# A change to a kernel

A Trainium2 kernel in raw Bass. Each change is traced through the code before it is run; then its result is given, and at the end why.

## The inputs

From the reference program:

~~~python
kernel_name = 'mk_gps_d2_gnn_r16_9e2c30'
~~~

The reference program's inputs, by name, type and shape:

~~~text
x: float32 [3125, 256]
src: int32 [100000]
dst: int32 [100000]
L0_gnn_Wq: float32 [2, 256, 256]
L0_gnn_Wk: float32 [2, 256, 256]
L0_gnn_Wv: float32 [2, 256, 256]
L0_gnn_Wo: float32 [2, 256, 256]
L0_gnn_ln_g: float32 [2, 256]
L0_gnn_ln_b: float32 [2, 256]
L0_gnn_w1: float32 [256, 1024]
L0_gnn_b1: float32 [1024]
L0_gnn_w2: float32 [1024, 256]
L0_gnn_b2: float32 [256]
L0_mix_w_qkv: float32 [768, 256, 5]
L0_mix_bn_gamma: float32 [768]
L0_mix_bn_beta: float32 [768]
L0_mix_w_dw: float32 [768, 1, 5]
L0_mix_w_pw: float32 [768, 32, 1]
L0_mix_w_res: float32 [256, 512, 1]
L0_mix_b_res: float32 [256]
L0_ffn_attention_mask: float32 [8, 1, 1, 256]
L0_ffn_wr: float32 [256, 1]
L0_ffn_br: float32 [1]
L0_ffn_w1: float32 [256, 1024]
L0_ffn_b1: float32 [1024]
L0_ffn_w2: float32 [1024, 256]
L0_ffn_b2: float32 [256]
L1_gnn_W: float32 [256, 256]
L1_mix_Wq: float32 [4, 256, 256]
L1_mix_Wk: float32 [4, 256, 256]
L1_mix_Wv: float32 [4, 256, 256]
L1_mix_Wo: float32 [4, 256, 256]
L1_mix_bo: float32 [4, 256]
L1_mix_ln1_g: float32 [4, 256]
L1_mix_ln1_b: float32 [4, 256]
L1_mix_W1: float32 [4, 256, 1024]
L1_mix_b1: float32 [4, 1024]
L1_mix_W2: float32 [4, 1024, 256]
L1_mix_b2: float32 [4, 256]
L1_mix_ln2_g: float32 [4, 256]
L1_mix_ln2_b: float32 [4, 256]
L1_ffn_W_gat: float32 [256, 16]
L1_ffn_att_src: float32 [4, 4]
L1_ffn_att_dst: float32 [4, 4]
L1_ffn_b_gat: float32 [16]
L1_ffn_ln_gamma: float32 [16]
L1_ffn_ln_beta: float32 [16]
L1_ffn_W1: float32 [4, 256, 512]
L1_ffn_b1: float32 [4, 512]
L1_ffn_W2: float32 [4, 512, 256]
L1_ffn_b2: float32 [4, 256]
L1_ffn_edge_index: int32 [2, 65536]
~~~

## The kernel

This version passes the check below. Parts that the changes do not touch are left out, as marked.

~~~python
from contextlib import ExitStack, contextmanager
import math
import numpy as np
import concourse.bass as bass
from concourse import mybir
F32 = mybir.dt.float32
I32 = mybir.dt.int32
BF16 = mybir.dt.bfloat16
ALU = mybir.AluOpType
ACT = mybir.ActivationFunctionType
AX = mybir.AxisListType.X
N, D, E = 3125, 256, 100000
P = 125
# ... lines 14 to 18 left out
HEADS, DK = 8, 32
# ... lines 20 to 35 left out
INQKV, SOFT, INOUT, INMLP = 14, 16, 10, 23
MIX = 768
E2 = 65536
MAXNORM = float(np.float32(1.0) - np.float32(1e-5))
ATANH_MAX = 0.5 * math.log((1.0 + MAXNORM) / (1.0 - MAXNORM))
class Names:
    pass
class Fetch:
    def __init__(self, nc, name):
        self.sem, self.due = nc.alloc_semaphore("fetched_" + name), 0
# ... lines 46 to 65 left out
def phase(nc, g, *names):
    COUNT[0] += 1
    sems = [nc.alloc_semaphore(f"{n}_{COUNT[0]}") for n in names]
    with nc.Block() as block:
        yield block, dict(zip(names, sems))
    for rested in RESTING:
        nc.release_semaphore(rested)
    RESTING.clear()
    numbers = [sem.num for sem in sems]
    nc.clear_and_free_semaphores(sems)
    RESTING.extend(nc.alloc_semaphore(f"resting_{COUNT[0]}_{n}", num=n) for n in numbers)
# ... lines 77 to 84 left out
def before(eng, sem, t, unit=1, more=0, light=False):
    (eng.wait_ge if light else hold_on(eng))(sem, (t + 1) * unit + more)
def this(eng, sem, t, unit=1, more=0, light=False):
    (eng.wait_ge if light else hold_on(eng))(sem, (t + 2) * unit + more)
def landed(eng, sem, t, unit, light=False):
    (eng.wait_ge if light else hold_on(eng))(sem, (t + 1) * unit)
class Steps:
    def __init__(self, eng, sem, t=None, per=0):
        self.eng, self.sem, self.t, self.per, self.n = eng, sem, t, per, 0
    def __call__(self, ins):
        self.n += 1
        ins.then_inc(self.sem, 1)
        hold(self.eng, self.sem, self.n if self.t is None else self.t * self.per + self.n)
    def end(self):
        assert self.t is None or self.n == self.per, (self.n, self.per)
def col(ap, t, width=1):
    return ap[:, bass.ds(t * width, width)]
def setup(nc, ctx):
    g = Names()
    arena = ctx.enter_context(nc.sbuf_tensor("arena", [128, 39104], F32))
    def view(off, size, parts=128):
        return arena[0:parts, off:off + size]
    g.view = view
# ... lines 108 to 117 left out
    def sb(name, shape, dt=F32):
        return ctx.enter_context(nc.sbuf_tensor(name, shape, dt))
    visit_src, steer = sb("visit_src", [128, NV], I32), sb("steer", [128, 2 * NV], I32)
    visit_rel = sb("visit_rel", [128, NV])
    g.srcv, g.relv = visit_src[:, :], visit_rel[:, :]
    g.pe_steer, g.act_steer, g.wide_steer = steer[0:1, :], steer[32:33, :], steer[64:65, 0:NV]
    g.visit_src, g.visit_rel, g.steer = visit_src, visit_rel, steer
    g.ident = sb("ident", [128, 128])
    g.ident_b = sb("ident_b", [128, 128], BF16)
    g.lane = sb("lane", [128, 1])
    g.own_visit = sb("own_visit", [128, 16])[:, :]
    g.own_head = sb("own_head", [128, HEADS])[:, :]
    g.head_own = sb("head_own", [HEADS, 128])[:, :]
    g.cat = sb("cat", [128, 2 * MIX + 64])
    g.iota = sb("iota", [128, 128])
    g.ones = sb("ones", [128, 128])
    g.unit = sb("unit", [P, NT])
    g.dinv = sb("dinv", [P, NT])
# ... lines 136 to 141 stand in the diff
    g.w2 = sb("w2", [128, 2048])
    g.vec = sb("vec", [128, 64])
    g.brow = sb("brow", [3, 256])
    g.ones_b = sb("ones_b", [3, 128], BF16)[:, :]
    g.stage_ht = sb("stage_ht", [128, 512 + MIX])
    g.stage_all = g.stage_ht[:, 0:512]
    g.stage = g.stage_all[0:P, :]
    g.ht = g.stage_ht[:, 512:512 + MIX]
    g.h1 = sb("h1", [128, 2 * MIX])
    g.o_all = sb("o", [128, MIX])
    g.o = g.o_all[0:P, :]
# ... lines 153 to 164 left out
def constants(nc, g):
    with phase(nc, g, "made", "filled", "step") as (block, s):
        it = g.view(0, 128).bitcast(I32)
        lane_i = g.view(128, 1).bitcast(I32)
        part_i = g.view(129, 2).bitcast(I32)
        part_f = g.view(131, 2)
        head_i = g.view(140, 128, HEADS).bitcast(I32)
        head_f = g.view(270, 128, HEADS)
        @block.gpsimd
        def _(pool):
            nc.gpsimd.iota(it, [[1, 128]], base=0, channel_multiplier=0).then_inc(s["made"], 1)
            nc.gpsimd.iota(lane_i, [[1, 1]], base=0, channel_multiplier=1).then_inc(s["made"], 1)
            nc.gpsimd.memset(g.ident[:, :], 0.0).then_inc(s["made"], 1)
# ... lines 178 to 192 stand in the diff
            V.tensor_scalar(head_i, it[0:HEADS, :], HEADS - 1, None, ALU.bitwise_and)
            step(V.tensor_copy(g.iota[:, :], it))
            V.tensor_copy(part_f, part_i)
            step(V.tensor_copy(head_f, head_i))
            V.tensor_scalar(g.own_visit, g.iota[:, 0:16], part_f[:, 0:1], None, ALU.is_equal)
            V.tensor_scalar(g.own_head, g.iota[:, 0:HEADS], part_f[:, 1:2], None, ALU.is_equal)
            V.tensor_scalar(g.head_own, head_f, g.lane[0:HEADS, :], None, ALU.is_equal)
            dve.wait_ge(s["filled"], 1)
            step(V.tensor_copy(g.ident_b[:, :], g.ident[:, :]))
def plan_visits(nc, g, src, dst, d, x, low, first_weights):
    VC = 8
# ... lines 204 to 245 left out
    with phase(nc, g, "loaded", "iotas", "step", "key_ready", "key_stored", "key_back", "tau_ready", "gathered",
               "made", "turned", "kept", "keys_stored", "keys_back", "stored", "pad_ready", "steer_out", "cast", "linked",
# ... lines 248 to 303 left out
        def _(dve):
            step = Steps(dve, s["step"])
# ... lines 306 to 313 left out
            c3 = cmp.rearrange("p (k t) -> p k t", t=24)
            step(V.tensor_tensor(c3, last.unsqueeze(2).to_broadcast([TP, VC, 24]),
                                 thr.unsqueeze(1).to_broadcast([TP, VC, 24]), ALU.is_ge))
            step(V.tensor_reduce(wl, c3, AX, ALU.add))
# ... lines 318 to 351 left out
            V.scalar_tensor_tensor(inn, df, 1.0, inn, ALU.add, ALU.mult).then_inc(s["made"], 1)
            V.tensor_copy(relb, rel).then_inc(s["cast"], 1)
            for c in range(VC):
                dve.wait_ge(s["turned"], c + 1)
# ... lines 356 to 358 left out
                V.tensor_copy(g.relv[:, out], b[:, 256:256 + VP]).then_inc(s["kept"], 1)
# ... lines 360 to 379 left out
        def _(pe):
# ... lines 381 to 385 left out
            for c in range(VC):
                if c >= 2:
                    pe.wait_ge(s["kept"], c - 1)
# ... lines 389 to 391 left out
                nc.tensor.transpose(bank[:, 256:256 + VP], rel[:, a:b], g.ident[0:VP, 0:VP]).then_inc(s["turned"], 1)
# ... lines 393 to 400 left out
def layernorm(nc, g, x, out, gamma=None, beta=None, side=None, counted=False):
# ... lines 402 to 407 left out
    with phase(nc, g, "step", "counted", "var_ready", "std_ready", "ready", "scaled", "loaded", "side_a", "side_b") as (block, s):
# ... lines 409 to 416 left out
        def _(dve):
            step = Steps(dve, s["step"])
# ... lines 419 to 431 left out
            step(V.reciprocal(rstd, std))
# ... lines 433 to 436 left out
            if gamma is not None:
                dve.wait_ge(s["loaded"], 32)
                for n in range(NT // 5):
                    five = O3[:, 5 * n:5 * n + 5, :]
                    dve.wait_ge(s["scaled"], 5 * n + 5)
# ... lines 442 to 444 left out
            with dve.Fori(0, half // 5) as i:
                for n in range(5):
                    t = i * 5 + n
                    V.tensor_scalar(col(out, t, D), col(x, t, D), col(rstd, t), col(shift, t), ALU.mult,
                                    ALU.add).then_inc(s["scaled"], 1)
        @block.scalar
        def _(act):
            act.wait_ge(s["var_ready"], 1)
            nc.scalar.activation(std, var, ACT.Sqrt, bias=g.eps[0:P, :], scale=1.0 / D).then_inc(s["std_ready"], 1)
# ... lines 454 to 456 left out
            with act.Fori(0, (NT - half) // 5) as i:
                for n in range(5):
                    t = i * 5 + (half + n)
                    nc.scalar.activation(col(out, t, D), col(x, t, D), ACT.Identity, bias=col(shift, t),
                                         scale=col(rstd, t)).then_inc(s["scaled"], 1)
# ... lines 462 to 467 left out
def tile_pass(nc, g, src, nk, outs, loads, finish, scale=None, shift=None, affine=None, hidden=None, bias=False, tables=None,
# ... lines 469 to 485 left out
    with phase(nc, g, "loaded", "staged", "turned", "fetched", "up_a", "up_b", "act_a", "act_b", "down",
               "stored", "written_a", "written_b", "side_a", "side_b", "steered", "step", "bias", "taken") as (block, s):
# ... lines 488 to 490 left out
        def _(sp):
            for dst, dram in loads:
                sp.dma_start(dst, dram, allow_slow_non_contiguous=True).then_inc(s["loaded"], 16)
            if tables:
# ... lines 495 to 498 left out
                def put(t, u):
                    this(sp, s["stored"], t)
                    if also:
                        this(sp, s["taken"], t, more=1)
# ... lines 503 to 516 left out
        def _(act):
# ... lines 518 to 520 left out
            if also:
                act.sem_inc(s["taken"], 2)
            def stage(t, u):
                kw = {} if scale is None else {"scale": col(scale, t)}
                if shift is not None:
                    kw["bias"] = col(shift, t)
                nc.scalar.activation(stage_[u], src[:, bass.ds(t * (row or C), C)], ACT.Copy if shift is None else ACT.Identity,
                                     **kw).then_inc(s["staged"], 1)
            def round_(i, u, ahead):
                t = i * 2 + u
                if ahead:
                    this(act, s["turned"], t)
                    stage(t + 2, u)
                if also:
                    this(act, s["down"], t)
                    if tables:
                        before(act, s["written_b"] if u else s["written_a"], i, 16 * len(tables))
                    also(nc.scalar, t, u).then_inc(s["taken"], 1)
                if hidden:
                    for j in range(nj):
                        if j % half == 0:
                            this(act, s["up_b"] if j else s["up_a"], t)
                            if not j:
                                before(act, s["down"], t)
                        ins = nc.scalar.activation(h1[:, j, :], up(j), hidden[1], bias=home.vec[:, j:j + 1])
# ... lines 546 to 558 left out
        def _(pe):
            pe.sem_inc(s["turned"], 1)
# ... lines 561 to 563 left out
            def turn(t, u):
                this(pe, s["staged"], t)
                for k in range(nk):
                    ins = nc.tensor.transpose(psT_[u][:, k, :], stage_[u][:, k * 128:(k + 1) * 128], g.ident[0:P, 0:P])
                ins.then_inc(s["turned"], 1)
            def round_(t, u, last):
                hT = hT_[u]
                this(pe, s["fetched"], t)
# ... lines 572 to 583 left out
                if also:
                    before(pe, s["taken"], t)
                for wt, ps in outs:
                    for m, left in enumerate(lhs):
                        if hidden and m % half == 0:
                            this(pe, s["act_b"] if m else s["act_a"], t)
                        ins = nc.tensor.matmul(ps[u], left, wt(m), start=(m == 0), stop=(m == len(lhs) - 1 and not bias))
                    if bias and hidden:
                        ins = nc.tensor.matmul(ps[u], g.ones[0:1, 0:P], home.brow[0:1, :], start=False, stop=True)
                    elif bias:
                        this(pe, s["bias"], 0)
# ... lines 595 to 605 left out
        def _(dve):
# ... lines 607 to 609 left out
            def fetch(t, u):
                this(dve, s["turned"], t)
# ... lines 612 to 635 left out
            if bias and not hidden:
                split_bias(nc, g, Steps(dve, s["step"])).then_inc(s["bias"], 2)
# ... lines 638 to 642 left out
    V, (hi, rest, mid) = nc.vector, g.bias_parts
# ... lines 644 to 651 left out
def pair_pass(nc, g, src, H, func, finish, ready, scale=None, shift=None, affine=None, side=None, weave=None,
# ... lines 653 to 672 left out
    with phase(nc, g, "staged", "turned", "fetched", "up", "act", "down", "kept", "side_a", "side_b", "step", "bias") as (block, s):
# ... lines 674 to 676 left out
        def _(act):
            def put(i):
                t, n = pairs[i]
                if i:
                    act.wait_ge(s["turned"], i)
# ... lines 682 to 700 left out
        def _(pe):
            places = Places(weave.sum_pair if weave else None)
            def turn(i):
# ... lines 704 to 709 left out
                ins.then_inc(s["turned"], 1)
            turn(0)
            all_here(pe)
            for i, (t, n) in enumerate(pairs):
# ... lines 714 to 726 left out
                if i:
                    pe.wait_ge(s["kept"], t)
                for u in range(n):
# ... lines 730 to 733 left out
                    if i == 0 and u == 0:
                        pe.wait_ge(s["bias"], 1)
# ... lines 736 to 739 left out
        def _(dve):
            places = Places(weave.add_pair if weave else None)
            all_here(dve)
            def fetch(i):
                n = pairs[i][1]
                dve.wait_ge(s["turned"], i + 1)
# ... lines 746 to 755 left out
            split_bias(nc, g, Steps(dve, s["step"])).then_inc(s["bias"], 1)
            for i, (t, n) in enumerate(pairs):
# ... lines 758 to 761 left out
                for u in range(n):
                    finish(nc.vector, t + u, u, down).then_inc(s["kept"], 1)
                places(n)
                if stats is not None:
                    dve.wait_ge(s["kept"], t + n)
# ... lines 767 to 825 left out
class Ranking:
# ... lines 827 to 837 left out
        self.count, self.first, self.through = (g.view(at + 128 + 64 * n, 64) for n in range(3))
# ... lines 839 to 846 left out
    def counted(self, V, sem, first=0, last=None):
# ... lines 848 to 850 left out
    def counted_by_squares(self, S, made, sem, first):
        apart = [self.marks[n][:, 0:EC // 2].bitcast(BF16) for n in range(2)]
        def near(b):
            S.activation(apart[b % 2], self.key, ACT.Square, bias=self.g.iota[:, b:b + 1], scale=-1.0).then_inc(made, 1)
        near(first)
        for n, b in enumerate(range(first, self.buckets)):
# ... lines 857 to 861 left out
            S.activation(self.oh[b], apart[b % 2], ACT.Relu, bias=1.0, scale=-1.0, accum_out=self.count[:, b:b + 1]).then_inc(sem, 1)
# ... lines 863 to 907 left out
class RankByLow(Ranking):
# ... lines 909 to 918 left out
    def load(self, sp, loaded):
        for raw, row in ((self.raw_d, 1), (self.raw_s, 0)):
            sp.dma_start(raw, self.ei[row].rearrange("(p c) -> p c", p=128)).then_inc(loaded, 16)
# ... lines 922 to 951 left out
class RankByHigh(Ranking):
    def __init__(self, nc, g, d, scatter):
        super().__init__(nc, g, 12800, HIGHS, WINDOWS)
        self.packed, self.places_i = g.places, g.cat[:, EC:2 * EC].bitcast(I32)
        high_i = g.view(38400 - EC, EC).bitcast(I32)
        self.counts, self.summed, self.steps = (nc.alloc_semaphore(f"high_{n}") for n in ("counts", "summed", "steps"))
        with phase(nc, g, "loaded", "tri", "step") as (block, s):
# ... lines 959 to 966 left out
            def _(dve):
                V = nc.vector
                step = Steps(dve, s["step"])
# ... lines 970 to 986 left out
    def add_pair(self, t, place):
        V, q = self.nc.vector, 3 * t + place
        if 2 * q < HIGHS:
            self.counted(V, self.counts, 2 * q, min(2 * q + 2, HIGHS))
        if q == 28:
            V.wait_ge(self.summed, 1)
            self.starts(V, Steps(V, self.steps))
# ... lines 994 to 1021 left out
def big_weights(g, w1, w2):
    H = w1.shape[1]
# ... lines 1024 to 1034 left out
def expert_mlp(nc, g, src, H, func, dst, rows, home, **more):
    down = [g.ps[0:P, 4 + u, 0:D] for u in range(2)]
    tile_pass(nc, g, src, 2, [(mm_weights(home.w2, D), down)], [], copy_into(down, dst, rows), hidden=(H, func), bias=True, home=home,
              **more)
def norm_factor(V, step, out, sumsq_root, limit):
    step(V.tensor_scalar(sumsq_root, sumsq_root, 1e-15, None, ALU.max))
    step(V.reciprocal(out, sumsq_root))
    step(V.tensor_scalar(out, out, limit, 1.0, ALU.mult, ALU.min))
def mix(nc, g, d, xn, x, w_qkv, gamma, beta, w_dw, w_pw, w_res, b_res, scatter, next_weights):
# ... lines 1044 to 1048 left out
    with phase(nc, g, "step", "squared", "summed", "rooted", "ready", "logged") as (block, s):
        scatter.beside(10)(block, s)
        @block.scalar
        def _(act):
# ... lines 1053 to 1056 left out
            nc.scalar.activation(za, n2, ACT.Ln, bias=1.0, scale=1.0)
            nc.scalar.activation(zb, n2, ACT.Ln, bias=1.0, scale=-1.0).then_inc(s["logged"], 1)
        @block.vector
        def _(dve):
            V = nc.vector
            step = Steps(dve, s["step"])
# ... lines 1063 to 1066 left out
            step(V.reciprocal(s1, nq))
# ... lines 1068 to 1075 left out
    made = [[g.ps[:, 2 + 3 * u + m, 0:2 * wide].rearrange("p (j r) -> p j r", r=wide) for m in range(3)] for u in range(2)]
# ... lines 1077 to 1079 left out
    with phase(nc, g, "staged", "turned", "fetched", "made", "kept", "kept_c") as (block, s):
# ... lines 1081 to 1083 left out
        def _(act):
            def put(i):
                t, n = pairs[i]
                if i >= 2:
                    act.wait_ge(s["turned"], i - 1)
                for u in range(n):
                    ins = nc.scalar.activation(stage[i % 2][:, u * D:(u + 1) * D], col(xn, t + u, D), ACT.Copy, scale=col(s1, t + u))
# ... lines 1091 to 1100 left out
        def _(pe):
            def turn(i):
# ... lines 1103 to 1110 left out
                ins.then_inc(s["turned"], 1)
            turn(0)
            g.proj_w.wait(pe)
            for i, (t, n) in enumerate(pairs):
# ... lines 1115 to 1117 left out
                if i >= 2:
                    pe.wait_ge(s["kept"], i - 1)
# ... lines 1120 to 1126 left out
        def _(dve):
            def fetch(i):
                n = pairs[i][1]
                dve.wait_ge(s["turned"], i + 1)
# ... lines 1131 to 1134 left out
            for i, (t, n) in enumerate(pairs):
# ... lines 1136 to 1140 left out
                ins.then_inc(s["kept"], 1)
# ... lines 1142 to 1145 left out
    with phase(nc, g, "loaded", "zeroed", "placed", "step", "means", "squares", "rooted", "ready", "done") as (block, s):
# ... lines 1147 to 1157 left out
        def _(act):
            act.wait_ge(s["means"], 1)
            for j in range(6):
                ins = nc.scalar.activation(g.view(12800, N), H3[:, j, :], ACT.Square, bias=nmean[:, j:j + 1],
# ... lines 1162 to 1164 left out
            nc.scalar.activation(sc, var, ACT.Sqrt, bias=g.eps[:, :], scale=1.0 / N).then_inc(s["rooted"], 1)
            act.wait_ge(s["ready"], 1)
            for j in range(6):
                ins = nc.scalar.activation(H3[:, j, :], H3[:, j, :], ACT.Relu, bias=sh[:, j:j + 1], scale=sc[:, j:j + 1])
# ... lines 1169 to 1171 left out
        def _(dve):
            V = nc.vector
            step = Steps(dve, s["step"])
# ... lines 1175 to 1183 left out
            step(V.reciprocal(sc, sc))
            step(V.tensor_tensor(sc, sc, gb, ALU.mult))
            step(V.tensor_tensor(sh, mean, sc, ALU.mult))
            V.tensor_tensor(sh, bb, sh, ALU.subtract).then_inc(s["ready"], 1)
    FT = g.b2
    psC = [g.ps[0:P, 4 * u:4 * u + 3, :].rearrange("p b n -> p (b n)") for u in range(2)]
    psO = [g.ps[:, 4 * u + 3, 0:4 * P].rearrange("p (k r) -> p k r", r=P) for u in range(2)]
    psF = [g.ps[0:P, 4 * u + 3, 0:D] for u in range(2)]
    with ExitStack() as ctx:
        small = g.cat[0:P, 2 * MIX:2 * MIX + 64]
        cat = [g.cat[0:P, 0:2 * MIX], g.h1[0:P, :]]
        nn = [small[:, 32 * u:32 * u + 12] for u in range(2)]
# ... lines 1196 to 1205 stand in the diff
                if not isinstance(t, int) or t >= 2:
                    this(eng, sem, t - 2)
            def slots(eng, slot):
                slot(0, 0, False, True, True)
                with eng.Fori(0, (NT - 3) // 2) as i:
                    slot(i * 2 + 1, 1, True, True, True)
                    slot(i * 2 + 2, 0, True, True, True)
                slot(NT - 2, 1, True, True, False)
                slot(NT - 1, 0, True, False, False)
            @block.tensor
            def _(pe):
                for q in (s["turned"], s["oturned"], s["made"]):
                    pe.sem_inc(q, 1)
                def turn(t, u):
                    this(pe, s["taken"], t)
                    two_before(pe, s["scaled"], t)
                    for j in range(6):
                        nc.tensor.transpose(psC[u][:, j * 128:(j + 1) * 128], hjT[u][:, j, :], g.ident[:, :])
                    for j in range(6, 12):
                        ins = nc.tensor.matmul(psC[u][:, j * 128:(j + 1) * 128], hjT[u][:, j - 6, :], BD[:, j - 6, :],
                                               start=True, stop=True)
                    ins.then_inc(s["turned"], 1)
                def residual(t, u):
                    this(pe, s["out_ready"], t)
                    two_before(pe, s["kept"], t)
                    for k in range(4):
                        ins = nc.tensor.transpose(psO[u][:, k, :], num[u][:, k * 128:(k + 1) * 128], g.ident[0:P, 0:P])
                    ins.then_inc(s["oturned"], 1)
                    this(pe, s["ofetched"], t)
                    for k in range(4):
                        ins = nc.tensor.matmul(psF[u], oT[u][:, k, :], g.w2[:, k * D:(k + 1) * D], start=(k == 0), stop=(k == 3))
                    ins.then_inc(s["made"], 1)
                def slot(t, u, behind, ahead, ahead2):
                    if behind:
                        residual(t - 1, 1 - u)
                    if ahead2:
                        turn(t + 2, u)
                turn(0, 0)
                turn(1, 1)
                slots(pe, slot)
# ... lines 1246 to 1252 stand in the diff
                    nc.scalar.copy(hjT[u], H3[:, :, bass.ds(t * P, P)]).then_inc(s["taken"], 1)
                def norm(t, u, n, ready, ap, squares):
                    this(act, s[ready], t)
                    nc.scalar.activation(squares, ap, ACT.Square,
                                         accum_out=nn[u][:, 2 * n:2 * n + 1]).then_inc(s[f"sq{n + 1}"], 1)
# ... lines 1258 to 1305 stand in the diff
                    V.tensor_tensor(num[u], num[u], den[u], ALU.mult).then_inc(s["out_ready"], 1)
                def keep(t, u):
                    step = Steps(dve, s["step3"], t, 3)
                    this(dve, s["nn3"], t)
                    norm_factor(V, step, nn[u][:, 8:9], nn[u][:, 5:6], ATANH_MAX)
                    step.end()
# ... lines 1312 to 1321 stand in the diff
    sq = g.b3
    fives = [slice(5 * n * D, 5 * (n + 1) * D) for n in range(NT // 5)]
    with phase(nc, g, "squared", "summed", "rooted", "tanhed", "step", "scaled", "added") as (block, s):
        scatter.beside(20)(block, s)
        @block.sync
        def _(sp):
            g.proj_w.start(sp, next_weights)
            for n, five in enumerate(fives):
                sp.wait_ge(s["added"], n + 1)
                g.x_out.start(sp, [(d.x_kept[:, five], x[:, five])])
        @block.scalar
        def _(act):
# ... lines 1334 to 1339 left out
        def _(dve):
            V = nc.vector
            step = Steps(dve, s["step"])
# ... lines 1343 to 1347 left out
            step(V.reciprocal(zb, nq))
            step(V.tensor_tensor(za, za, zb, ALU.mult))
            for n in range(NT // 5):
                V.tensor_tensor(F3[:, 5 * n:5 * n + 5, :], F3[:, 5 * n:5 * n + 5, :],
                                za[:, 5 * n:5 * n + 5].unsqueeze(2).to_broadcast([P, 5, D]), ALU.mult).then_inc(s["scaled"], 1)
                if n:
                    dve.wait_ge(s["scaled"], n)
                    V.tensor_tensor(x[:, fives[n - 1]], x[:, fives[n - 1]], FT[:, fives[n - 1]], ALU.add).then_inc(s["added"], 1)
            dve.wait_ge(s["scaled"], NT // 5)
            V.tensor_tensor(x[:, fives[-1]], x[:, fives[-1]], FT[:, fives[-1]], ALU.add).then_inc(s["added"], 1)
def vector_phase(nc, g, program):
    with phase(nc, g, "step") as (block, s):
        @block.vector
        def _(dve):
            program(nc.vector, Steps(dve, s["step"]))
def graph_attention_layer(nc, g, d, Wo, gam, bet, upcoming, scatter, first):
# ... lines 1364 to 1387 left out
    def split(V, t, u):
        step = Steps(V, marks["cut"], t, 3)
# ... lines 1390 to 1404 left out
    with phase(nc, g, "step", "counted", "rooted") as (block, s):
# ... lines 1406 to 1418 left out
        def _(dve):
            V = nc.vector
            step = Steps(dve, s["step"])
# ... lines 1422 to 1425 left out
            step(V.reciprocal(z, z))
            V.tensor_tensor(g.agg.rearrange("p (t h c) -> p t h c", t=NT, h=HEADS), S4[:, :, :, 0:DK],
                            z.unsqueeze(3).to_broadcast([P, NT, HEADS, DK]), ALU.mult)
            if first:
                dve.wait_ge(s["rooted"], 1)
                step(V.reciprocal(g.dinv[:, :], g.coef[:, 2 * NT:3 * NT]))
# ... lines 1432 to 1438 left out
    add = add_into(down, g.h, g.unit)
# ... lines 1440 to 1455 left out
def edge_attention(nc, g, d):
# ... lines 1457 to 1471 left out
    cat = g.cat
    oh = [g.o_all[:, 0:GG * P], cat[:, 0:GG * P]]
    xT, top, minus = (cat[:, 500 + EP * n:500 + EP * (n + 1)] for n in range(3))
    link = [cat[:, 884 + 129 * n:884 + 129 * (n + 1)] for n in range(2)]
    conn = [cat[0:HEADS, 1142 + 32 * n:1142 + 32 * (n + 1)] for n in range(2)]
    spread = cat[0:HEADS, 1206:1242]
    ends = cat[:, 1242:1274].rearrange("p (n j) -> p n j", n=2)
    picked_ends = cat[:, 1274:1306].rearrange("p (n j) -> p n j", n=2)
    init = cat[:, 1306:1308]
    best, drop = cat[0:HEADS, 1308:1309], cat[0:HEADS, 1309:1310]
    drops = cat[0:HEADS, 1310:1318]
    first_row = cat[0:P, 1318:1319]
    factor = cat[0:P, 1320:1328]
    zeros = cat[0:P, 1328:1464].bitcast(BF16)
# ... lines 1486 to 1491 left out
    psC = g.ps[0:HEADS, 7, 128:160]
# ... lines 1493 to 1495 left out
    with phase(nc, g, "set", "chain", "one_hot", "picked", "multiplied", "reduced", "turned", "x_kept", "rowed", "ended", "crossed",
# ... lines 1497 to 1525 left out
        def _(dve):
            V = nc.vector
            chain = Steps(dve, s["chain"])
# ... lines 1529 to 1546 left out
            def reduce(k):
                b, at = k // SG, (k % SG) * GG * HEADS
                if b >= 2:
                    dve.wait_ge(s["turned"], b - 1)
# ... lines 1551 to 1576 left out
            def carry(b):
# ... lines 1578 to 1581 left out
                V.tensor_tensor_scan(spread[:, 1:VB + 1], C[:, 0:VB], psC[:, 0:VB], spread[:, 0:1], ALU.add, ALU.max)
                chain(V.tensor_tensor_scan(spread[:, 17:33][:, ::-1], C[:, VB:2 * VB][:, ::-1], psC[:, VB:2 * VB][:, ::-1], -BIG,
# ... lines 1584 to 1596 left out
            def rescale(b):
                _, at = nc.values_load_multi_w_load_instructions(
                    g.pe_steer[:, b * VB * 2:b * VB * 2 + 1], engines=[nc.vector.engine], min_val=0, max_val=(SLOTS - 1) * 512,
                    skip_runtime_bounds_check_because="a bank number masked to SLOTS, times 512")
                dve.wait_ge(s["factors"], b + 1)
                dve.wait_ge(s["summed"], 1 + b * VB)
                if b:
                    dve.wait_ge(s["zeroed"], b * VB)
                bank = flat[0:P, bass.ds(at[0], WIDE - 1)].rearrange("p (h c) -> p h c", c=DK + 1)
                V.tensor_tensor(bank, bank, factor.unsqueeze(2).to_broadcast([P, HEADS, DK + 1]), ALU.mult).then_inc(s["rescaled"], 1)
            one_hot(0)
            for k in range(GROUPS + LAG - 1):
# ... lines 1609 to 1616 left out
                if n == 1 and chained:
                    rescale(b - 1)
# ... lines 1619 to 1631 left out
        def _(pe):
# ... lines 1633 to 1650 left out
            def turn(b):
# ... lines 1652 to 1654 left out
                nc.tensor.transpose(psX, score[b % 2], g.ident[:, :]).then_inc(s["turned"], 1)
            def cross(b):
                pe.wait_ge(s["ended"], b + 1)
                nc.tensor.matmul(psC, g.own_head, ends.rearrange("p n j -> p (n j)"), start=True, stop=True).then_inc(s["crossed"], 1)
# ... lines 1659 to 1669 left out
            def add_up(k, crossing):
                b = k // SG
                _, at = nc.values_load_multi_w_load_instructions(
                    g.pe_steer[:, k * 2 * GG:k * 2 * GG + GG], engines=[nc.tensor.engine], min_val=0, max_val=(SLOTS - 1) * 512,
                    skip_runtime_bounds_check_because="a bank number masked to SLOTS, times 512")
# ... lines 1675 to 1701 left out
        def _(act):
            act.sem_inc(s["evicted"], 2)
            def keep_x(b):
                act.wait_ge(s["turned"], b + 1)
# ... lines 1706 to 1711 left out
            def factors(b):
# ... lines 1713 to 1717 left out
                nc.scalar.activation(factor, psF, ACT.Exp, scale=first_row).then_inc(s["factors"], 1)
            def weights(b):
# ... lines 1720 to 1722 left out
                nc.scalar.activation(weight, psA, ACT.Exp, scale=SCALE).then_inc(s["weights"], 1)
                if b >= 2:
                    act.wait_ge(s["z_kept"], SG * (b - 1))
                nc.scalar.activation(weight_z[b % 2], psA, ACT.Exp, scale=SCALE).then_inc(s["weights_z"], 1)
            def places(k):
                _, bank = nc.values_load_multi_w_load_instructions(
                    g.act_steer[:, k * 2 * GG:k * 2 * GG + GG], engines=[nc.scalar.engine], min_val=0, max_val=(SLOTS - 1) * 512,
                    skip_runtime_bounds_check_because="a bank number masked to SLOTS, times 512")
# ... lines 1731 to 1733 left out
                _, clean = nc.values_load_multi_w_load_instructions(
                    g.pe_steer[:, k * 2 * GG + GG:(k + 1) * 2 * GG], engines=[nc.scalar.engine], min_val=0, max_val=(SLOTS - 1) * 512,
                    skip_runtime_bounds_check_because="a bank number masked to SLOTS, times 512")
# ... lines 1737 to 1788 left out
    marks, through, zeros, tri = take(2 * NT), take(NT), take(NT), take(P)
# ... lines 1790 to 1812 left out
            step = Steps(dve, s["step"])
# ... lines 1814 to 1870 left out
def table_pass(nc, g, d, scatter):
# ... lines 1872 to 1874 left out
    made = [g.ps[0:P, 4 + u, 0:D] for u in range(2)]
# ... lines 1876 to 1882 left out
    with phase(nc, g, "staged", "turned", "fetched", "made", "high", "rest", "mid", "low", "x_out", *[f"written{n}" for n in range(R)]) as (block, s):
# ... lines 1884 to 1897 left out
        def _(act):
            def put(t):
                if t >= 2:
                    act.wait_ge(s["turned"], t - 1)
                nc.scalar.activation(stage[t % 2], col(g.h, t, D), ACT.Copy).then_inc(s["staged"], 1)
# ... lines 1903 to 1907 left out
            for t in range(NT):
# ... lines 1909 to 1913 left out
                nc.scalar.activation(cut(t)[0], made[t % 2], ACT.Copy, scale=col(g.dinv, t)).then_inc(s["high"], 1)
# ... lines 1915 to 1918 left out
        def _(pe):
            def turn(t):
# ... lines 1921 to 1925 left out
                ins.then_inc(s["turned"], 1)
# ... lines 1927 to 1938 left out
        def _(dve):
            V = nc.vector
            def fetch(t):
                dve.wait_ge(s["turned"], t + 1)
# ... lines 1943 to 1963 left out
class Convolution:
    RG = 3
    def __init__(self, nc, g, d, scatter):
# ... lines 1967 to 1973 left out
        self.hot, self.summed, self.added, self.back = (nc.alloc_semaphore(f"conv_{n}") for n in ("hot", "summed", "added", "back"))
# ... lines 1975 to 2027 left out
                step = Steps(dve, s["step"])
# ... lines 2029 to 2070 left out
        _, home = nc.values_load_multi_w_load_instructions(
            g.act_steer[:, k * 2 * GG + GG + 2 * (q % 2):k * 2 * GG + GG + 2 * (q % 2) + 2], engines=[dve.engine], min_val=0,
            max_val=(NT - 1) * D, skip_runtime_bounds_check_because="a window clamped below NT, times 256")
# ... lines 2074 to 2081 left out
def linear_attention(nc, g, a, d, l, conv):
# ... lines 2083 to 2092 left out
    def keep(V, t, u):
        if t:
            V.wait_ge(marks["taken"], t + 2)
# ... lines 2096 to 2107 left out
    tile_pass(nc, g, y, 2, [(lambda c: two[:, c], couple), (mm_weights(wts[2], D), ps[2])], [], keep, affine=aff,
              scale=g.stat[:, 2 * NT:3 * NT], shift=g.stat[:, 3 * NT:4 * NT], side=together(peaks, conv.beside(NT, places=INQKV, behind=2)), weave=conv.woven(1),
              ready=[g.proj_w, g.small_a], also=keep_both)
    S = float(DK) ** -0.25
# ... lines 2112 to 2122 left out
    with phase(nc, g, "kcol", "kturn", "kmax", "krow", "ksub", "kexp", "qsub", "qexp", "zeroed", "masked", "step", "made", "ready",
# ... lines 2124 to 2160 left out
            step = Steps(dve, s["step"])
# ... lines 2162 to 2201 left out
        def _(act):
            for n in range(FIVES):
                act.wait_ge(s["ksub"], n + 1)
                five = k[:, 5 * n * D:5 * (n + 1) * D]
                nc.scalar.activation(five, five, ACT.Exp, scale=S).then_inc(s["kexp"], 1)
            for n, (a, b) in enumerate(halves):
                act.wait_ge(s["qsub"], n + 1)
                some = q[:, a * D:b * D]
                nc.scalar.activation(some, some, ACT.Exp, scale=S).then_inc(s["qexp"], 1)
# ... lines 2211 to 2214 left out
def transformer(nc, g, a, d, conv):
    y = g.h
    for l in range(4):
# ... lines 2218 to 2224 left out
        mlp(nc, g, y, 1024, ACT.Gelu, y, g.unit, ready=[g.mlp_w, g.small_b], affine=(g.vec[:, 32:34], g.vec[:, 34:36]),
            scale=g.stat[:, 2 * NT:3 * NT], shift=g.stat[:, 3 * NT:4 * NT], side=side,
            weave=conv.woven(2, MORE), stats=y if l < 3 else None)
    conv.finish(y)
class SortedEdges:
# ... lines 2230 to 2240 left out
    def prepare(self):
# ... lines 2242 to 2262 left out
        with phase(nc, g, "blank", "blocks", "seq", "step", "cast", "steers", "turn", "linked", "ended", "turned", "stored",
# ... lines 2264 to 2288 left out
            def _(dve):
                V = nc.vector
                step = Steps(dve, s["step"])
# ... lines 2292 to 2317 left out
                dve.wait_ge(s["turned"], 3)
# ... lines 2319 to 2324 left out
            def _(pe):
                pe.wait_ge(s["cast"], 1)
                for n, ap in enumerate((src_f, rel_f)):
# ... lines 2328 to 2331 left out
                    ins.then_inc(s["turned"], 1)
# ... lines 2333 to 2336 left out
                ins.then_inc(s["turned"], 1)
class Lookup:
# ... lines 2339 to 2341 left out
    def __init__(self, nc, g, d, edges, ad):
        self.nc, self.g, self.d, self.edges, self.ad = nc, g, d, edges, ad
        self.raw = [g.view(21400 + 1024 * n, 1024).bitcast(BF16) for n in range(2)]
# ... lines 2345 to 2349 left out
        self.hot, self.looked, self.kept, self.blank = (nc.alloc_semaphore(f"look_{n}") for n in ("hot", "looked", "kept", "blank"))
        self.share = TILES // EX4
        self.place = {"PE": 0, "DVE": 0}
    def feed(self, eng):
# ... lines 2354 to 2358 left out
        eng.dma_start(self.raw[b % 2], self.d.rel2[b * n:(b + 1) * n].partition_broadcast(128)).then_inc(self.came[b % 2], 16)
# ... lines 2360 to 2394 left out
    def compare(self, V, b):
# ... lines 2396 to 2398 left out
        V.tensor_scalar(self.oh[b % 2], self.raw[b % 2], self.g.lane[:, :], None, ALU.is_equal).then_inc(self.hot, 1)
    def keep(self, V, b):
        V.wait_ge(self.looked, b + 1)
        V.tensor_copy(self.edges.rows[:, b * self.B:(b + 1) * self.B, 20:24],
                      self.bank[b % 2].rearrange("p (t h) -> p t h", h=HEADS4)).then_inc(self.kept, 1)
    def add_pair(self, t, place):
        V, q = self.nc.vector, self.place["DVE"]
# ... lines 2406 to 2415 left out
    def sum_pair(self, t, place):
# ... lines 2417 to 2422 left out
        if first % self.B == 0:
            pe.wait_ge(self.hot, b + 1)
            if b >= 2:
                pe.wait_ge(self.kept, b - 1)
        _, at = nc.values_load_multi_w_load_instructions(
            self.edges.at_look[:, first:first + 2], engines=[pe.engine], min_val=0, max_val=(WINDOWS - 1) * HEADS4,
            skip_runtime_bounds_check_because="a window clamped below WINDOWS, times 4")
# ... lines 2430 to 2436 left out
    def close(self):
        self.nc.clear_and_free_semaphores(self.got + self.came + [self.hot, self.looked, self.kept, self.blank])
        self.nc.all_engine_barrier()
def edge_weights(nc, g, look):
# ... lines 2441 to 2450 left out
    psR, psC = g.ps[0:1, 6, 0:256], g.ps[:, 7, 0:1]
    with phase(nc, g, "ordered", "turned", "step", "put", "rowed", "carried", "turned_back") as (block, s):
        @block.vector
        def _(dve):
            V = nc.vector
            step = Steps(dve, s["step"])
# ... lines 2457 to 2460 left out
            dve.wait_ge(s["turned"], 1)
# ... lines 2462 to 2485 left out
        def _(pe):
# ... lines 2487 to 2489 left out
            ins.then_inc(s["turned"], 1)
            for n in range(2):
# ... lines 2492 to 2495 left out
                nc.tensor.matmul(psC, rows[0:1, 384:512], g.ones[0:1, 0:1], start=True, stop=True).then_inc(s["turned_back"], 1)
    top = fwd.rearrange("p (c k h) -> p c k h", c=CHUNKS, h=HEADS4)
    A = natural(across)
    with phase(nc, g, "turned", "step", "shifted", "expd") as (block, s):
        @block.tensor
        def _(pe):
            for k in range(CS):
                ins = nc.tensor.transpose(flat[:, k * 128:(k + 1) * 128], own[:, k * 128:(k + 1) * 128], g.ident[:, :])
            ins.then_inc(s["turned"], 1)
        @block.vector
        def _(dve):
            V = nc.vector
            step = Steps(dve, s["step"])
# ... lines 2509 to 2511 left out
            dve.wait_ge(s["turned"], 1)
# ... lines 2513 to 2532 left out
def edge_totals(nc, g, d, E, total, x_back, third, back):
# ... lines 2534 to 2603 left out
    with phase(nc, g, "step", "shifted", "expd") as (block, s):
        T3, ad = total.table, total.ad
        num, Z, M = mine[:, :, 0:16], mine[:, :, 16:20], mine[:, :, 20:24]
# ... lines 2607 to 2614 left out
            step = Steps(dve, s["step"])
# ... lines 2616 to 2641 left out
def experts(nc, g, a, d, out):
    H, EX = HEADS4, EX4
# ... lines 2644 to 2676 left out
    spare = g.view(14100, H)
    with phase(nc, g, "step", "table", "ad", "spare", "stored", "ad_stored", "ad_back") as (block, s):
        @block.sync
        def _(sp):
            sp.wait_ge(s["spare"], 1)
            sp.dma_start(d.adt[N:WINDOWS * 128, :], spare[0:WINDOWS * 128 - N, :]).then_inc(s["ad_stored"], 16)
# ... lines 2683 to 2691 left out
        def _(dve):
            V = nc.vector
            step = Steps(dve, s["step"])
            V.memset(spare, 0.0).then_inc(s["spare"], 1)
# ... lines 2696 to 2734 left out
    with phase(nc, g, "lowset", "step", "var", "std", "shifted", "expd") as (block, s):
# ... lines 2736 to 2742 left out
        def _(act):
            act.wait_ge(s["var"], 1)
            nc.scalar.activation(q1, v1, ACT.Sqrt, bias=g.eps[0:P, :], scale=1.0 / 16).then_inc(s["std"], 1)
# ... lines 2746 to 2748 left out
        def _(dve):
            V = nc.vector
            step = Steps(dve, s["step"])
# ... lines 2752 to 2777 left out
            c3 = cmpb.rearrange("p (t e) -> p t e", e=16)
# ... lines 2779 to 2848 left out
        mlp(nc, g, g.h, 1024, ACT.Relu, g.x, g.unit, ready=[g.mlp_w, g.small_b], weave=rank, stats=g.x)
# ... lines 2850 to 2886 left out
~~~

## The check

Each version is built for the chip and then run in the instruction-level simulator with its race detector on. The run must end, and the outputs must be finite and agree with the reference within bounds. A version can fail by a data race, a semaphore race, a deadlock, NaN or inf, wrong values, a read of memory that it has not written, or a refusal by the build. The simulator fills memory that was never written with NaN and refuses most reads of bytes that still belong to an earlier tile.

## Change 1, to the kernel above

~~~diff
--- before.py
+++ after.py
@@ -136,6 +136,7 @@
     g.stat = sb("stat", [P, 8 * NT])
     g.coef = sb("coef", [P, 4 * NT])
     g.eps = sb("eps", [128, 1])
+    g.tiny = sb("tiny", [128, 1])
     g.parts = view(38912, 6 * NT, P)
     g.places = view(38400, E2 // 128).bitcast(I32)
     g.w1 = sb("w1", [128, 2048])
@@ -178,15 +179,16 @@
             nc.gpsimd.memset(g.ones[:, :], 1.0).then_inc(s["made"], 1)
             nc.gpsimd.memset(g.unit[:, :], 1.0).then_inc(s["made"], 1)
             nc.gpsimd.memset(g.eps[:, :], 1e-5).then_inc(s["made"], 1)
+            nc.gpsimd.memset(g.tiny[:, :], 1e-15).then_inc(s["made"], 1)
             nc.gpsimd.memset(g.ones_b, 1.0).then_inc(s["made"], 1)
-            pool.wait_ge(s["made"], 7)
+            pool.wait_ge(s["made"], 8)
             nc.gpsimd.affine_select(out=g.ident[:, :], in_=g.ident[:, :], compare_op=ALU.not_equal, fill=1.0,
                                     base=0, pattern=[[-1, 128]], channel_multiplier=1).then_inc(s["filled"], 1)
         @block.vector
         def _(dve):
             V = nc.vector
             step = Steps(dve, s["step"])
-            dve.wait_ge(s["made"], 7)
+            dve.wait_ge(s["made"], 8)
             V.tensor_copy(g.lane[:, :], lane_i)
             V.tensor_scalar(part_i[:, 0:1], lane_i, 3, None, ALU.logical_shift_right)
             V.tensor_scalar(part_i[:, 1:2], lane_i, HEADS - 1, None, ALU.bitwise_and)
@@ -1196,10 +1198,10 @@
         ks = [small[:, 32 * u + 16:32 * u + 32] for u in range(2)]
         num = [g.stage[:, 0:512], g.w2[0:P, 1024:1536]]
         spare = [g.view(37950, 512), g.w2[:, 1536:2048]]
-        den = [w[0:P, :] for w in spare]
+        den = [g.view(38462, 512, P), g.o[:, 0:512]]
         hjT = [w.rearrange("p (j r) -> p j r", r=P) for w in (g.ht[:, 0:6 * P], g.w1[:, 1024:1024 + 6 * P])]
         oT = [w[:, 0:4 * P].rearrange("p (k r) -> p k r", r=P) for w in spare]
-        with phase(nc, g, "taken", "turned", "sq1", "nn1", "scaled", "sq3", "nn3", "out_ready",
+        with phase(nc, g, "taken", "turned", "sq1", "nn1", "factored", "scaled", "sq3", "nn3", "out_ready",
                    "oturned", "ofetched", "made", "kept", "step2", "step3", "step4") as (block, s):
             scatter.along(190, "out_ready", range(1, NT + 1))(block, s)
             def two_before(eng, sem, t):
@@ -1246,7 +1248,7 @@
                 residual(NT - 1, 0)
             @block.scalar
             def _(act):
-                for q in (s["sq1"], s["nn1"], s["sq3"], s["nn3"], s["ofetched"], s["taken"]):
+                for q in (s["sq1"], s["nn1"], s["scaled"], s["sq3"], s["nn3"], s["ofetched"], s["taken"]):
                     act.sem_inc(q, 1)
                 def take(t, u):
                     two_before(act, s["turned"], t)
@@ -1258,48 +1260,60 @@
                     this(act, s[f"sq{n + 1}"], t)
                     nc.scalar.activation(nn[u][:, 2 * n + 1:2 * n + 2], nn[u][:, 2 * n:2 * n + 1],
                                          ACT.Sqrt).then_inc(s[f"nn{n + 1}"], 1)
+                def scale(t, u):
+                    this(act, s["factored"], t)
+                    f = nn[u][:, 6:7]
+                    to, raw = (w.rearrange("p (g c) -> p g c", g=16) for w in (cat[u], psC[u]))
+                    nc.scalar.activation(to[:, :, 0:64], raw[:, :, 0:64], ACT.Relu, scale=f)
+                    nc.scalar.activation(to[:, :, 64:96], raw[:, :, 64:96], ACT.Copy, scale=f)
+                    nc.scalar.activation(den[u].rearrange("p (g d) -> p g d", g=16), raw[:, :, 64:96], ACT.Identity,
+                                         bias=g.tiny[0:P, :], scale=f).then_inc(s["scaled"], 1)
                 def last(t, u):
-                    norm(t, u, 2, "out_ready", num[u], g.o[:, 0:512])
+                    norm(t, u, 2, "out_ready", num[u], cat[u][:, 0:512])
                     this(act, s["oturned"], t)
                     nc.scalar.copy(oT[u], psO[u]).then_inc(s["ofetched"], 1)
                 def slot(t, u, behind, ahead, ahead2):
+                    if ahead:
+                        if behind:
+                            this(act, s["out_ready"], t - 1)
+                        norm(t + 1, 1 - u, 0, "turned", psC[1 - u], cat[1 - u])
                     if behind:
                         last(t - 1, 1 - u)
                     if ahead:
-                        norm(t + 1, 1 - u, 0, "turned", psC[1 - u], cat[1 - u])
+                        scale(t + 1, 1 - u)
                     if ahead2:
                         take(t + 2, u)
                 take(0, 0)
                 take(1, 1)
                 norm(0, 0, 0, "turned", psC[0], cat[0])
+                scale(0, 0)
                 slots(act, slot)
                 last(NT - 1, 0)
             @block.vector
             def _(dve):
                 V = nc.vector
-                for q in (s["scaled"], s["out_ready"], s["kept"]):
+                for q in (s["factored"], s["out_ready"], s["kept"]):
                     dve.sem_inc(q, 1)
                 def views(u):
                     c3 = cat[u].rearrange("p (g c) -> p g c", g=16)
                     q, k, v = (c3[:, :, c * 32:(c + 1) * 32] for c in range(3))
                     return c3, q, k, v, num[u].rearrange("p (g d) -> p g d", g=16), den[u].rearrange("p (g d) -> p g d", g=16)
-                def rescale(t, u):
-                    step = Steps(dve, s["step2"], t, 3)
+                def factor(t, u):
+                    step = Steps(dve, s["step2"], t, 2)
                     this(dve, s["nn1"], t)
-                    norm_factor(V, step, nn[u][:, 6:7], nn[u][:, 1:2], ATANH_MAX)
+                    root, f = nn[u][:, 1:2], nn[u][:, 6:7]
+                    step(V.tensor_scalar(root, root, 1e-15, None, ALU.max))
+                    step(V.reciprocal(f, root))
                     step.end()
-                    f = nn[u][:, 6:7]
-                    c3, q, k, v, _, _ = views(u)
-                    raw = psC[u].rearrange("p (g c) -> p g c", g=16)
-                    V.tensor_scalar(c3[:, :, 0:64], raw[:, :, 0:64], f, 0.0, ALU.mult, ALU.max)
-                    V.tensor_scalar(v, raw[:, :, 64:96], f, None, ALU.mult).then_inc(s["scaled"], 1)
+                    V.tensor_scalar(f, f, ATANH_MAX, 1.0, ALU.mult, ALU.min).then_inc(s["factored"], 1)
+                def attend(t, u, ahead):
+                    step = Steps(dve, s["step4"], t, 3)
+                    c3, q, k, v, n3, d3 = views(u)
                     this(dve, s["scaled"], t)
-                def attend(t, u):
-                    step = Steps(dve, s["step4"], t, 4)
-                    c3, q, k, v, n3, d3 = views(u)
                     V.tensor_reduce(ks[u], k, AX, ALU.add)
-                    step(V.tensor_scalar(d3, v, 1e-15, None, ALU.add))
                     step(V.reciprocal(den[u], den[u]))
+                    if ahead:
+                        factor(t + 1, 1 - u)
                     step(V.tensor_tensor(n3, q, v, ALU.mult))
                     step(V.tensor_tensor(n3, n3, ks[u].unsqueeze(2).to_broadcast([P, 16, 32]), ALU.mult))
                     step.end()
@@ -1312,10 +1326,10 @@
                     this(dve, s["made"], t)
                     V.scalar_tensor_tensor(col(FT, t, D), psF[u], nn[u][:, 8:9], brw, ALU.mult, ALU.add).then_inc(s["kept"], 1)
                 def slot(t, u, behind, ahead, ahead2):
-                    rescale(t, u)
-                    attend(t, u)
+                    attend(t, u, ahead)
                     if behind:
                         keep(t - 1, 1 - u)
+                factor(0, 0)
                 slots(dve, slot)
                 keep(NT - 1, 0)
     F3 = FT.rearrange("p (t n) -> p t n", t=NT)
~~~

### Trace

1. The diff, in order.
 - Setup: new `g.tiny` [128,1].
 - `constants`: one more Pool memset with an increment of `made`; both waits go from 7 to 8.
 - mix: `den` moves from the `spare` buffers to `g.view(38462, 512, P)` and `g.o[:, 0:512]`.
 - mix: new semaphore `factored`. `scaled` is now primed by ScalarE instead of VectorE.
 - ScalarE: new `scale` with three activations from `psC[u]` into `cat[u]` and `den[u]`. The junk output of `last` moves from `g.o` to `cat[u][:, 0:512]`. The slot order changes and gains a wait on `out_ready`.
 - VectorE: `rescale` becomes `factor` (2 steps), and `attend` drops to 3 steps with `factor(t + 1)` inside it.

2. Is 8 the right count? The increments are two iotas, then ident, ones, unit, eps, tiny and ones_b, so 8. Both waits then see every producer. `g.tiny` is written in this phase, long before mix reads it. `g.tiny` itself holds 4 bytes per partition.

3. Step counts. In `factor` the max and the reciprocal make 2, and the third operation increments `factored`. In `attend` the reciprocal and two multiplies make 3. Both `end()` asserts hold, and the waits are t*2+n and t*3+n on separate semaphores. The reduce into `ks[u]` has no step of its own, but the stepped reciprocal behind it on the same queue separates it from its reader.

4. Semaphore values. `scaled` is primed to 1 and `scale(t)` brings it to t+2. VectorE's `this(scaled, t)` asks for t+2. PE's `two_before(scaled, t)` asks for t, which is scale(t-2). At t=2 PE wants 2, which is scale(0); at t=24 it wants 24, which is scale(22). `factored` follows the same arithmetic. Each has one incrementing engine.

5. Can the reordered queues deadlock?
 - First trips: ACT runs take(0), take(1), norm(0), then scale(0), which waits for factored(0). VectorE issues factor(0) before the slots and needs only nn1(0).
 - Slot 0: ACT runs norm(1), then scale(1), which needs factor(1). VectorE reaches factor(1) after scaled(0). Then take(2) lets PE's turn(2) run.
 - Slot 1: ACT waits for out_ready(0), then norm(2), last(0), scale(2). VectorE in attend(1) needs scaled(1) and nn1(2), both earlier than scale(2). keep(0) needs nn3(0) and made(0). PE's residual(0) needs ofetched(0), which `last(0)` issues before scale(2).
 - Middle slot 12: ACT waits for out_ready(11), then norm(13), last(11), scale(13). attend(12) supplies factor(13) after nn1(13).
 - Slot 24 has no ahead part, and last(24) waits for out_ready(24). No cycle.

6. Does anything in the small buffers race?
 - `cat[1-u]`: norm(t+1) overwrites it after out_ready(t-1), so attend(t-1) is finished. norm's own wait on sq1 and last's wait on sq3 separate the junk writes from the following writes.
 - `num[u]`: attend(t) writes after scaled(t). ScalarE issued scale(t) behind last(t-2), which had waited for its square and for oturned(t-2).
 - `nn[..][6]`: factor(t+1) follows scaled(t), so scale(t-1) has read the old factor.
 - `den[u]` between scale(t) and attend(t-2): out_ready(t-2) orders them.
 These all close.

7. PSUM and operands. `psC[u]` occupies banks 4u to 4u+2, and ScalarE is now its only reader. PE rewrites it after `scaled`. PSUM to SBUF is legal for ScalarE, with scale and bias as per-partition operands. Relu of raw times f equals the former multiply and max. `den` gets f*raw + 1e-15, so the formula is kept.

8. Who else owns the bytes of the new `den[0]`? `g.view(38462, 512, P)` covers arena columns 38462 to 38974. Setup has `g.places = view(38400, E2 // 128)`, columns 38400 to 38912, and `g.parts = view(38912, 6 * NT, P)`. With NT = 25 (3125/125), parts ends at 39062. So `den[0]` covers columns 62 to 511 of `places` on 125 partitions, and 62 columns of `parts`. The old `den[0]` sat in `spare[0]`, columns 37950 to 38462, touching only columns 0 to 61 of `places`.

9. Is `places` live here? `scatter.along(190, "out_ready", range(1, NT + 1))` runs inside this very phase, with `beside(10)` before it and `beside(20)` after. `RankByHigh` takes `g.places` as its `packed` buffer and is also handed `scatter`. A [128, 512] int32 tensor has one entry per edge of E2 = 65536, and one column per scatter of 128 rows fits a budget of 190 in this phase. The other named candidate, `g.cat`, is overwritten by tile values here. The old overlap of 62 columns would be harmless only if those columns were already consumed. The body of the scatter and the lines that fill `places` are left out, so this is a strong reading, not a proof.

10. Followed through on that reading: scale(0) writes columns 62 to 511 of `places`, then scale(2), scale(4) and later even tiles rewrite them, with VectorE's in-place reciprocal between. The scatter is paced by `out_ready` increments. Nothing printed makes ScalarE or VectorE wait for the scatter's reads: `scale` waits for `factored`, and the slot waits for `out_ready`, which VectorE increments. So a DMA reading its offsets after out_ready(1) is unordered with scale(2). The offsets would also be float bit patterns, a second fault that might show as a bad address. No printed line of this phase names `parts`.

11. Weighing. The semaphore protocol, step counts, tiny buffer and PSUM handover all close. The riskiest new access is the `den[0]` write over `places`, and no printed line orders it with the scatter. If `places` is dead during mix, the change holds. If it feeds the running scatter, the unordered write against the offset read is the expected first report. The forecast leans to a data race.

Verdict before the run: it fails with a data race (chance of passing: 42 in 100).

### Result

The version passed the check. It also gave the right result on a Trainium2 chip.

## Why change 1 passed

A near version failed with a data race:

~~~text
RaceCondition: Single-core race (core 0)
WRITE(arena) without proper synchronization with prior op WRITE(arena) which is Activation instruction #164, but this WRITE is only synchronized with Activation instructions through #162.
Prior Instruction I-3289 : ACT TensorCopy out=[dt.float32@arena_set+37950:[[39104, 128], [1, 500]]] in=[dt.float32@ps_set+1536:[[4096, 128], [1, 500]]]  update:S[ofetched_7]++1
[cut]
~~~

From that version to this one:

~~~diff
--- before.py
+++ after.py
@@ -1199,5 +1199,5 @@
         num = [g.stage[:, 0:512], g.w2[0:P, 1024:1536]]
         spare = [g.view(37950, 512), g.w2[:, 1536:2048]]
-        den = [w[0:P, :] for w in spare]
+        den = [g.view(38462, 512, P), g.o[:, 0:512]]
         hjT = [w.rearrange("p (j r) -> p j r", r=P) for w in (g.ht[:, 0:6 * P], g.w1[:, 1024:1024 + 6 * P])]
         oT = [w[:, 0:4 * P].rearrange("p (k r) -> p k r", r=P) for w in spare]
@@ -1270,5 +1270,5 @@
                                          bias=g.tiny[0:P, :], scale=f).then_inc(s["scaled"], 1)
                 def last(t, u):
-                    norm(t, u, 2, "out_ready", num[u], g.o[:, 0:512])
+                    norm(t, u, 2, "out_ready", num[u], cat[u][:, 0:512])
                     this(act, s["oturned"], t)
                     nc.scalar.copy(oT[u], psO[u]).then_inc(s["ofetched"], 1)
~~~

ScalarE's new `scale` now writes `den`, and the riskiest place is the bytes shared with `oT`. In slot t ScalarE issues `last(t-1, 1-u)`, which ends in `nc.scalar.copy(oT[u], psO[u])`, then at once `scale(t+1, 1-u)`.

The near version had `den = [w[0:P, :] for w in spare]`, so both wrote `spare[1-u]`. The message names the copy to arena+37950 (`oT[0]`) as Activation #164. The unnamed WRITE is likely `scale`'s third activation. The wait on `sq3` inside `last` covers its Square, fitting "through #162". `factored` adds nothing, since `factor` waits only for the older `nn1`. PE's read of `oT` in `residual` was unguarded too.

In the kernel before the change VectorE wrote `den`, after `keep` had waited for `made`. Now `[g.view(38462, 512, P), g.o[:, 0:512]]` separates the bytes. As `g.o` becomes `den[1]`, the junk square goes to `cat[u][:, 0:512]`, free after `out_ready`; `sq1`, `sq3` and `nn1` through `factored` order its later overwrites.

The deciding rule, from the message, is that two ScalarE writes to the same bytes need a completion wait or an explicit drain between them. The Trainium skill's "ScalarE: Activation LUTs" says back-to-back ACTIVATEs overlap by about 93 ns.

The trace in hindsight. Steps 9 to 11 went wrong; the column arithmetic of step 8 is right. Step 9 took `g.places` as offsets of the running scatter from a matching size and a budget of 190, step 10 built a race on that, and step 11 made it the forecast. Step 8 had itself computed that the old `den[0]`, columns 37950 to 38462, wrote columns 0 to 61 of `places` for every even tile in a kernel that passes. That speaks against columns 0 to 61 of `places` being live there. Step 9 set it aside by supposing those columns already consumed. The result shows no harmful overlap with `places` or with the 62 columns of `parts`.

Step 6 checked `den[u]` only against `attend(t-2)`. No step asked why `den` left `spare` while `oT` stayed, or why the junk square left `g.o`. The printed `oT = [... for w in spare]` and the order `last` then `scale` would have shown the hazard and its closure. The counts in steps 2 to 4 and the order in step 5 stand.

To carry over. When a scratch buffer's writer moves to another engine, check each alias of its old bytes against the waits that the new writer holds, since the old writer's waits do not move with it. A matching size does not show that an overlapped buffer is live, least of all where the passing kernel already overwrites part of it.
